# A change to a kernel

A Trainium2 kernel in raw Bass. Each change is traced through the code before it is run; then its result is given, and at the end why.

## The inputs

From the reference program:

~~~python
kernel_name = 'mk_decoder_postln_d2_seqx_r8_a44d4e'
~~~

The reference program's inputs, by name, type and shape:

~~~text
x: float32 [32, 128, 128]
ctx_1024: float32 [32, 128, 128]
mask_BxS2_bk0: bool [32, 128]
mask_Bx1xSxS2_ik1: int32 [32, 1, 128, 128]
L0_attn_Wk: float32 [128, 128]
L0_attn_Wv: float32 [128, 128]
L0_attn_Wr: float32 [128, 128]
L0_attn_Wo: float32 [128, 128]
L0_attn_spatial_decay: float32 [128]
L0_attn_spatial_first: float32 [128]
L0_attn_mix_k: float32 [128]
L0_attn_mix_v: float32 [128]
L0_attn_mix_r: float32 [128]
L0_xattn_sa_wq: float32 [128, 1024]
L0_xattn_sa_wk: float32 [128, 1024]
L0_xattn_sa_wv: float32 [128, 1024]
L0_xattn_sa_wo: float32 [1024, 128]
L0_xattn_sa_bo: float32 [128]
L0_xattn_ca_wq: float32 [128, 1024]
L0_xattn_ca_wk: float32 [128, 1024]
L0_xattn_ca_wv: float32 [128, 1024]
L0_xattn_ca_wo: float32 [1024, 128]
L0_xattn_ca_bo: float32 [128]
L0_xattn_ln1_g: float32 [128]
L0_xattn_ln1_b: float32 [128]
L0_xattn_ln2_g: float32 [128]
L0_xattn_ln2_b: float32 [128]
L0_xattn_ln3_g: float32 [128]
L0_xattn_ln3_b: float32 [128]
L0_xattn_fc1_w: float32 [128, 512]
L0_xattn_fc1_b: float32 [512]
L0_xattn_fc2_w: float32 [512, 128]
L0_xattn_fc2_b: float32 [128]
L0_ffn_norm_weight: float32 [128]
L0_ffn_gate_w: float32 [8, 128]
L0_ffn_w1: float32 [8, 256, 128]
L0_ffn_b1: float32 [8, 256]
L0_ffn_w2: float32 [8, 128, 256]
L0_ffn_b2: float32 [8, 128]
L1_attn_Wq: float32 [128, 128]
L1_attn_bq: float32 [128]
L1_attn_Wk: float32 [128, 128]
L1_attn_bk: float32 [128]
L1_attn_Wv: float32 [128, 128]
L1_attn_bv: float32 [128]
L1_attn_Wo: float32 [128, 128]
L1_attn_bo: float32 [128]
L1_xattn_Wq: float32 [128, 128]
L1_xattn_bq: float32 [128]
L1_xattn_Wk: float32 [128, 128]
L1_xattn_bk: float32 [128]
L1_xattn_Wv: float32 [128, 128]
L1_xattn_bv: float32 [128]
L1_xattn_Wo: float32 [128, 128]
L1_ffn_gate_w: float32 [8, 128]
L1_ffn_w1: float32 [8, 128, 448]
L1_ffn_w2: float32 [8, 448, 128]
L1_ffn_w3: float32 [8, 128, 448]
~~~

## The kernel

This version passes the check below. Parts that the changes do not touch are left out, as marked.

~~~python
from contextlib import ExitStack
import concourse.bass as bass
from concourse import mybir
F32 = mybir.dt.float32
BF16 = mybir.dt.bfloat16
ALU = mybir.AluOpType
ACT = mybir.ActivationFunctionType
AX = mybir.AxisListType
B, T, D = 32, 128, 128
NB = 4
NIT = B // NB
W = NB * T
# ... lines 13 to 39 left out
def build(nc, ins, out):
    ctx = ExitStack()
    with ctx:
# ... lines 43 to 46 left out
        bank = [ctx.enter_context(nc.psum_tensor(f"bank{i}", [128, BANK], F32)) for i in range(8)]
# ... lines 48 to 102 left out
        mask8 = [[m.bitcast(mybir.dt.uint8) for m in pair] for pair in mask32]
# ... lines 104 to 127 left out
        class rk:
# ... lines 129 to 133 left out
            exps = signal("rk_exps", "act")
# ... lines 135 to 137 left out
            res_sum = signal("rk_res_sum", "dve")
# ... lines 139 to 141 left out
        class at:
# ... lines 143 to 148 left out
            v_sb = sem("at_v_sb")
            scores = sem("at_scores")
            maxes = sem("at_maxes")
            probs = sem("at_probs")
# ... lines 153 to 159 left out
            res_sum = sem("at_res_sum")
# ... lines 161 to 165 left out
        class ff:
# ... lines 167 to 172 left out
            res_sum = sem("ff_res_sum")
# ... lines 174 to 201 left out
        class l1:
# ... lines 203 to 206 left out
            turned = sem("l1_turned")
# ... lines 208 to 211 left out
            scores = sem("l1_scores")
            maxes = sem("l1_maxes")
            probs = sem("l1_probs")
# ... lines 215 to 220 left out
            v_sb = sem("l1_v_sb")
            out_ready = sem("l1_out_ready")
            xb_sb = sem("l1_xb_sb")
            res_sum = sem("l1_res_sum")
            stats = sem("l1_stats")
            normed = sem("l1_normed")
        class lx:
# ... lines 228 to 230 left out
            turned = sem("lx_turned")
# ... lines 232 to 236 left out
            v_sb = sem("lx_v_sb")
            scores = sem("lx_scores")
# ... lines 239 to 243 left out
            res_sum = sem("lx_res_sum")
            stats = sem("lx_stats")
            normed = sem("lx_normed")
        class g1:
# ... lines 248 to 252 left out
            exps = sem("g1_exps")
# ... lines 254 to 346 left out
        def rwkv_pe(pe):
# ... lines 348 to 360 left out
            def back(n, s):
                pe.wait_ge(rk.gated, done(n, 1, 1))
                pe.wait_ge(rk.res_sum, done(n, 1, 0))
# ... lines 364 to 368 left out
        def rwkv_act(act):
            def front(n, s):
# ... lines 371 to 382 left out
                nc.scalar.activation(flat(rk_er[s]), bank[3 + 3 * s][:, :], ACT.Exp, scale=-1.0)\
                    .then_inc(rk.exps, 1)
# ... lines 385 to 387 left out
        def rwkv_dve(dve):
            def front(n, s):
                pass
            def back(n, s):
                dve.wait_ge(rk.exps, done(n, 1, 1))
# ... lines 393 to 410 left out
                tt(res[:].rearrange("p b d -> p (b d)"), bank[7][:, :], X4[:, n, :], ALU.add)\
                    .then_inc(rk.res_sum, 1)
# ... lines 413 to 436 left out
        def softmax_pe(pe, stage, n, scores, vaug, probs, probsT_sb, heads, headsT, wo, dh, wring, hook=None):
            nt = HEADS * dh // 128
            for step, g_s, g_t, g_v, b_ot, b_wo in steps():
                if g_s is not None:
                    pe.wait_ge(stage.probs, done(n, NG, g_s - 1))
                    scores(g_s)
# ... lines 443 to 450 left out
                if g_t is not None:
                    pe.wait_ge(stage.probs, done(n, NG, g_t + 1))
                    pe.wait_ge(stage.probsT_sb, done(n, NG, g_t - 1))
                    for h in range(GH):
                        last = nc.tensor.transpose(bank[PT_BANK + g_t % 2][:, h * T:(h + 1) * T],
                                                   probs[g_t % 2][:, h, :], ident[:])
# ... lines 457 to 484 left out
        def softmax_act(act, stage, n, nmax, probs, probsT_sb, hook=None):
            def exps(g):
                act.wait_ge(stage.maxes, done(n, NG, g + 1))
                act.wait_ge(stage.probsT, done(n, NG, g - 1))
                for h in range(GH):
                    last = nc.scalar.activation(probs[g % 2][:, h, :], bank[S_BANK + g % 2][:, h * T:(h + 1) * T],
                                                ACT.Exp, bias=nmax[:, g % 4, h:h + 1])
                last.then_inc(stage.probs, 1)
            for step, g_s, g_t, g_v, b_ot, b_wo in steps():
                if g_s is not None:
                    exps(g_s)
# ... lines 496 to 502 left out
        def softmax_dve(dve, stage, n, nmax, recip, heads, headsT, dh, out_per, xb_, hook=None):
            nt = HEADS * dh // 128
            used = 0
            for step, g_s, g_t, g_v, b_ot, b_wo in steps():
                if g_s is not None:
                    dve.wait_ge(stage.scores, done(n, NG, g_s + 1))
# ... lines 509 to 560 left out
        UNITS = 2 * B
        def need(eng, s, count):
            if count > 0:
                eng.wait_ge(s, count)
# ... lines 565 to 570 left out
        def attention_pe(pe):
            def values(u):
                need(pe, at.xT_sb, u + 1)
                return w_att[unit(u)[0]], at_xT[u % 2][:, 0, :], at_xT[u % 2][:, unit(u)[0], :]
            def project(step, place, u, piece):
                (wq, wk, _, _), xT, cT = values(u)
                o = ring(step, place)
                for j in range(4):
                    t = 4 * (piece % 2) + j
                    w, src = ((wq, xT), (wk, cT))[piece // 2]
                    last = nc.tensor.matmul(o[:, j * T:(j + 1) * T], w[:, t * 128:(t + 1) * 128], src,
                                            start=True, stop=True)
                last.then_inc(at.qk_ready, 1)
            def value(step, place, u, j):
                (_, _, wv, _), _, cT = values(u)
# ... lines 586 to 593 left out
            def weigh(step, place, u, half):
                need(pe, at.probsT_sb, 4 * u + 2 * half + 2)
                need(pe, at.v_sb, 2 * u + half + 1)
# ... lines 597 to 604 left out
            def score(u, pair):
                b = unit(u)[1]
                for odd in range(2):
                    p = odd * DH0
                    nc.tensor.matmul(bank[2 * pair + odd][:, :].rearrange("p (h t) -> p h t", h=GH),
                                     onerow[p:p + DH0, :],
                                     keymask[p:p + DH0, b * T:(b + 1) * T].unsqueeze(1).to_broadcast([DH0, GH, T]),
                                     start=True, stop=False, skip_group_check=True)
                for h in range(GH):
                    for odd in range(2):
                        p, t = odd * DH0, 4 * pair + h
                        last = nc.tensor.matmul(bank[2 * pair + odd][:, h * T:(h + 1) * T], at_q[u % 2][p:p + DH0, t, :],
                                                at_k[u % 2][p:p + DH0, t, :], start=False, stop=(h == GH - 1),
                                                skip_group_check=True)
                last.then_inc(at.scores, 1)
# ... lines 620 to 628 left out
            def output(step, place, u):
                wo = w_att[unit(u)[0]][3]
                need(pe, at.heads_sb, 2 * u + 2)
                for t in range(NT0):
                    last = nc.tensor.matmul(ring(step, place)[:, 0:D], at_headsT[:, t, :], wo[:, t * D:(t + 1) * D],
                                            start=(t == 0), stop=(t == NT0 - 1))
                last.then_inc(at.out_ready, 1)
            for u in range(-2, UNITS + 1):
                now, nxt, old, far = 0 <= u < UNITS, 0 <= u + 1 < UNITS, 0 <= u - 1, u + 2 < UNITS
                if old:
                    need(pe, at.v_sb, 2 * min(u, UNITS - 1) + 1)
                    need(pe, at.res_sum, u - 1)
# ... lines 641 to 643 left out
                if now:
                    need(pe, at.q_low_sb, u + 1)
                    need(pe, at.qk_sb, 3 * u + 3)
                    need(pe, at.probs, 4 * u - 2)
                    score(u, 0)
                    need(pe, at.probs, 4 * u)
                    score(u, 1)
                if old:
                    need(pe, at.v_sb, 2 * min(u, UNITS - 1) + 2)
                    output(u, 2, u - 1)
                if nxt:
                    need(pe, at.xT_sb, min(u + 2, UNITS))
                    project(u, 3, u + 1, 0)
                    need(pe, at.heads_sb, 2 * u - 1)
                    if u == 0:
                        need(pe, at.v_sb, 2)
                    project(u, 4, u + 1, 1)
                if now:
                    need(pe, at.heads_sb, 2 * u)
                    turn(u, 5, u, 0)
                if nxt:
                    need(pe, at.res_sum, u)
                    project(u, 6, u + 1, 2)
                if now:
                    need(pe, at.q_low_sb, min(u + 1, UNITS - 1) + 1)
                    turn(u, 7, u, 1)
                if nxt:
                    need(pe, at.qk_sb, 3 * (u + 1) + 1)
                    project(u, 8, u + 1, 3)
                if now:
# ... lines 674 to 678 left out
                if now:
# ... lines 680 to 687 left out
        def attention_act(act):
            def exps(u, g):
                act.wait_ge(at.maxes, 4 * u + g + 1)
                need(act, at.probsT, 4 * u - 4 + g + 1)
                for h in range(GH):
                    last = nc.scalar.activation(at_probs[:, g, h, :], bank[g][:, h * T:(h + 1) * T], ACT.Exp,
                                                bias=at_nmax[:, g, h:h + 1], accum_out=at_den[:, g, h:h + 1])
                last.then_inc(at.probs, 1)
            def project(step, place, u, piece):
                act.wait_ge(at.qk_ready, 4 * u + piece + 1)
                dst = (at_q, at_k)[piece // 2][u % 2][:, 4 * (piece % 2):4 * (piece % 2) + 4, :]
                if u >= 2:
                    act.wait_ge(at.scores, 2 * (u - 1))
                nc.scalar.activation(dst.rearrange("p t n -> p (t n)"), ring(step, place)[:, :], ACT.Copy,
                                     scale=DH0 ** -0.5 if piece < 2 else 1.0).then_inc(at.qk_sb, 1)
            def turned(step, place, u, g):
                act.wait_ge(at.probsT, 4 * u + g + 1)
                need(act, at.pv, 2 * u)
                nc.scalar.activation(at_probsT[:, g, :, :].rearrange("p h t -> p (h t)"), ring(step, place)[:, :],
                                     ACT.Copy).then_inc(at.probsT_sb, 1)
            for u in range(-2, UNITS + 1):
                now, nxt, far = 0 <= u < UNITS, 0 <= u + 1 < UNITS, u + 2 < UNITS
                if now:
                    exps(u, 0)
                    exps(u, 1)
                    exps(u, 2)
                if nxt:
                    project(u, 4, u + 1, 1)
                if now:
                    turned(u, 5, u, 0)
                    exps(u, 3)
                if nxt:
                    project(u, 6, u + 1, 2)
                if now:
                    turned(u, 7, u, 1)
                if nxt:
                    project(u, 8, u + 1, 3)
                if now:
                    turned(u, 9, u, 2)
                    turned(u, 11, u, 3)
# ... lines 728 to 732 left out
        def attention_dve(dve):
# ... lines 734 to 738 left out
            def greatest(u, g):
                dve.wait_ge(at.scores, 2 * u + g // 2 + 1)
                nc.vector.tensor_reduce(at_nmax[:, g, :], bank[g][:, :].rearrange("p (h t) -> p h t", h=GH),
                                        AX.X, ALU.max, negate=True).then_inc(at.maxes, 1)
            def scale(u, g):
                dve.wait_ge(at.probs, 4 * u + g + 1)
# ... lines 745 to 749 left out
            def project(step, place, u):
                dve.wait_ge(at.qk_ready, 4 * u + 1)
                if u >= 2:
                    dve.wait_ge(at.scores, 2 * (u - 1))
                nc.vector.tensor_scalar(at_q[u % 2][:, 0:4, :].rearrange("p t n -> p (t n)"), ring(step, place)[:, :],
                                        DH0 ** -0.5, None, ALU.mult).then_inc(at.q_low_sb, 1)
            def value(step, place, u, j):
                dve.wait_ge(at.v_ready, 2 * u + j + 1)
                nc.vector.tensor_copy(at_v[u % 2][:, j * 512:(j + 1) * 512], ring(step, place)[:, :])\
                    .then_inc(at.v_sb, 1)
            for u in range(-2, UNITS + 1):
                now, nxt, old = 0 <= u < UNITS, 0 <= u + 1 < UNITS, 0 <= u - 1
# ... lines 762 to 765 left out
                if now:
                    for g in range(4):
                        greatest(u, g)
                if now:
                    scale(u, 0)
                if old:
                    dve.wait_ge(at.out_ready, u)
                    dve.wait_ge(at.xb_sb, u)
                    nc.vector.tensor_tensor(at_res[s], ring(u, 2)[:, 0:D], at_xb[s], ALU.add).then_inc(at.res_sum, 1)
                if nxt:
                    project(u, 3, u + 1)
# ... lines 777 to 779 left out
                if now:
# ... lines 781 to 784 left out
                if now:
# ... lines 786 to 796 left out
        def attention_pool(pool):
            def biased(u):
                a, b = unit(u)
                need(pool, at.res_sum, u - 1)
                if a == 1:
                    pool.wait_ge(at.affine, b + 1)
                nc.gpsimd.tensor_tensor(at_xb[u % 2], (X, H)[a][:, b, :], rows[("sa_bo", "ca_bo")[a]][:, :], ALU.add)\
                    .then_inc(at.xb_sb, 1)
            biased(0)
            biased(1)
            for u in range(UNITS):
# ... lines 808 to 818 left out
                if u + 2 < UNITS:
                    biased(u + 2)
# ... lines 821 to 893 left out
        def tail0_pe(pe):
# ... lines 895 to 899 left out
            def ff_up(g, t):
                if t == 0:
                    need(pe, m0.init, g - 1)
                    need(pe, ff.res_sum, g)
# ... lines 904 to 920 left out
            def logits(g):
                pe.wait_ge(g0.tT_sb, g + 1)
                pe.wait_ge(ff.res_sum, min(g + 1, NIT - 1) + 1)
# ... lines 924 to 1029 left out
        def tail0_dve(dve):
# ... lines 1031 to 1049 left out
            def residual(g):
                dve.wait_ge(ff.down, g + 1)
                dve.wait_ge(ff.xb_sb, g + 1)
                nc.vector.tensor_tensor(flat4(ff_res), bank[7][:, :], flat4(ff_xb), ALU.add).then_inc(ff.res_sum, 1)
                dve.drain()
                measure(dve, ff_site, ff_res).then_inc(ff.stats, 1)
# ... lines 1056 to 1099 left out
            for n in range(-2, NIT + 1):
                first, second, now = n + 2 < NIT, 0 <= n + 1 < NIT, 0 <= n < NIT
                if now:
# ... lines 1103 to 1108 left out
                if now:
# ... lines 1110 to 1112 left out
                if now:
                    acc(n * E0 + 1)
                    acc(n * E0 + 2)
                if first:
                    residual(n + 2)
                if now:
# ... lines 1119 to 1121 left out
                if now:
# ... lines 1123 to 1127 left out
                if now:
# ... lines 1129 to 1131 left out
                if now:
                    acc(n * E0 + 6)
                if first:
                    outer_normal(n + 2)
        def tail0_pool(pool):
            for n in range(-2, NIT + 1):
                first = n + 2 < NIT
                if first:
                    need(pool, ff.res_sum, n + 2)
                    nc.gpsimd.tensor_tensor(ff_xb, by4(H4[:, n + 2, :]), row4("fc2_b"), ALU.add).then_inc(ff.xb_sb, 1)
                if n >= 1:
                    pool.wait_ge(m0.stats, n)
                    root(pool, m0_site, m0_site.mv[:, :, 1], lneps).then_inc(m0.rstd, 1)
                if first:
                    pool.wait_ge(ff.stats, n + 3)
                    root(pool, ff_site, ff_site.mv[:, :, 1], lneps).then_inc(ff.rstd, 1)
                    pool.wait_ge(ff.normed, n + 3)
                    nc.gpsimd.tensor_tensor(ff_res, ff_res, row4("ln3_g"), ALU.mult)
                    pool.drain()
                    nc.gpsimd.tensor_tensor(ff_res, ff_res, row4("ln3_b"), ALU.add).then_inc(ff.affine, 1)
                    pool.wait_ge(ff.sum_stats, n + 3)
                    root(pool, sum_site, sum_site.mv[:, :, 1], lneps).then_inc(ff.sum_rstd, 1)
                    pool.wait_ge(g0.stats, n + 3)
                    root(pool, g0_site, g0_sq, rmseps).then_inc(g0.rstd, 1)
                pool.drain()
        r = Room()
        QUAD = 4
        HD = DH1 // 2
        l1_plain = r.take(4, D)
        l1_turn = r.take(2, D)
        l1_trig = r.take(4, T)
        l1_bias = r.take(4)
        l1_slot = r.take(QUAD)
        l1_wturned = r.take(2, D)
        l1_ones = r.take(QUAD, 4 * DH1)
        l1_xT = [r.take(T) for _ in range(3)]
        l1_half = [r.take(2, 2, T) for _ in range(2)]
        l1_qk = [r.take(2, T) for _ in range(2)]
        l1_kblk = [r.take(QUAD, T) for _ in range(2)]
        l1_v = [r.take(QUAD, D) for _ in range(3)]
        l1_probs = [r.take(QUAD, QUAD, T) for _ in range(2)]
        l1_probsT = [r.take(QUAD, QUAD, T) for _ in range(2)]
        l1_nmax = [r.take(QUAD, QUAD) for _ in range(2)]
        l1_recip = r.take(T)
        l1_headsT = r.take(D)
        l1_xb = [r.take(D) for _ in range(2)]
        l1_res = [r.take(D) for _ in range(2)]
        l1_stats = r.take(6)
        l1_mv = [r.take(2) for _ in range(2)]
        l1_var = r.take(1)
        l1_rstd = [r.take(1) for _ in range(2)]
        QKV = 3 * D
        TURNED_ON_DVE = 2
        def ring1(b, g):
            return bank[4 + (4 * b + g) % 2]
        def turned1(eng, b, g):
            if b < 0:
                return
            if g == TURNED_ON_DVE:
                eng.wait_ge(l1.probsT_dve, b + 1)
            else:
                eng.wait_ge(l1.probsT_act, 3 * b + (0, 1, None, 2)[g] + 1)
        l1_spots = [bass.AP(v.tensor, v.offset, [v.ap[0], [D + DH1, QUAD], [QUAD * DH1, QUAD], [1, DH1]])
                    for v in l1_v]
        def attn1_pe(pe):
            def tables():
                pe.wait_ge(l1.tables, 1)
                for k in range(4):
                    nc.tensor.transpose(bank[4][:, k * T:(k + 1) * T], l1_plain[:, k, :], ident[:])
                for k in range(2):
                    last = nc.tensor.transpose(bank[5][:, k * T:(k + 1) * T], l1_turn[:, k, :], ident[:])
                last.then_inc(l1.tables_ready, 1)
            def tokens(t):
                need(pe, l1.v_sb, min(t, B - 1) + 1)
                need(pe, l1.res_sum, t - 1)
                need(pe, l1.xT_sb, min(t + 3, B))
                nc.tensor.transpose(bank[7][:, 0:T], X[:, t + 3, :], ident[:]).then_inc(l1.turned, 1)
            def project(b):
                xT = l1_xT[b % 3]
                pe.wait_ge(l1.xT_sb, b + 1)
                need(pe, l1.turned_halves, b)
# ... lines 1213 to 1222 stand in the diff
                                            start=True, stop=True)
                last.then_inc(l1.scores, 1)
            def turn(b, g):
                pe.wait_ge(l1.probs, QUAD * b + g + 1)
                turned1(pe, b - (g < 2), (g - 2) % 4)
                for h in range(QUAD):
                    last = nc.tensor.transpose(ring1(b, g)[:, h * T:(h + 1) * T], l1_probs[b % 2][:, g, h, :], ident[:])
                last.then_inc(l1.probsT, 1)
            def weigh(b):
# ... lines 1232 to 1238 stand in the diff
                            w = weights[:, s, 32 * j:32 * j + 32] if k else l1_ones[:, s, :]
                            last = nc.tensor.matmul(bank[7][32 * j:32 * j + 32, (1 - k) * T:(2 - k) * T], w,
                                                    l1_probsT[b % 2][:, j, s, :], start=(s == 0), stop=(s == QUAD - 1),
                                                    skip_group_check=True)
                last.then_inc(l1.pv, 1)
            def output(t):
                if 1 <= t <= B:
                    pe.wait_ge(l1.heads_sb, t)
                    nc.tensor.matmul(bank[7][:, 0:D], l1_headsT, w_l1[:, QKV:QKV + D], start=True, stop=True)\
                        .then_inc(l1.out_ready, 1)
                if 0 <= t + 1 < B:
                    if t < 1:
                        pe.wait_ge(l1.xT_sb, t + 4)
                    nc.tensor.matmul(bank[7][:, D:2 * D], l1_xT[(t + 1) % 3], w_l1[:, 2 * D:3 * D],
                                     start=True, stop=True).then_inc(l1.v, 1)
# ... lines 1254 to 1279 stand in the diff
                act.wait_ge(l1.maxes, QUAD * b + g + 1)
                need(act, l1.probsT, QUAD * (b - 2) + g + 1)
                for h in range(QUAD):
                    last = nc.scalar.activation(l1_probs[b % 2][:, g, h, :], bank[g][:, h * T:(h + 1) * T], ACT.Exp,
                                                bias=l1_nmax[b % 2][:, g, h:h + 1])
                last.then_inc(l1.probs, 1)
            def turned(b, g):
                act.wait_ge(l1.probsT, QUAD * b + g + 1)
                need(act, l1.pv, b - 1)
                nc.scalar.activation(l1_probsT[b % 2][:, g, :, :].rearrange("p h t -> p (h t)"), ring1(b, g)[:, :],
                                     ACT.Copy).then_inc(l1.probsT_act, 1)
            def tokens(t):
                act.wait_ge(l1.turned, t + 4)
# ... lines 1293 to 1313 stand in the diff
                dve.wait_ge(l1.probsT, QUAD * b + TURNED_ON_DVE + 1)
                need(dve, l1.pv, b - 1)
                nc.vector.tensor_copy(l1_probsT[b % 2][:, TURNED_ON_DVE, :, :].rearrange("p h t -> p (h t)"),
                                      ring1(b, TURNED_ON_DVE)[:, :]).then_inc(l1.probsT_dve, 1)
            def rope(b):
                dve.wait_ge(l1.qk, b + 1)
                need(dve, l1.kblk, b - 1)
                for k in range(4):
                    last = nc.vector.scalar_tensor_tensor(l1_half[b % 2][:, k // 2, k % 2, :],
                                                          bank[6][:, k * T:(k + 1) * T], l1_bias[:, k:k + 1],
                                                          l1_trig[:, k, :], ALU.add, ALU.mult)
                last.then_inc(l1.turned_halves, 1)
            def heads(b):
                dve.wait_ge(l1.pv, b + 1)
                need(dve, l1.out_ready, b)
                nc.vector.reciprocal(l1_recip, bank[7][:, T:2 * T])
                dve.drain()
                nc.vector.tensor_tensor(l1_headsT, bank[7][:, 0:T], l1_recip, ALU.mult).then_inc(l1.heads_sb, 1)
            def values(b):
                dve.wait_ge(l1.v, b + 1)
                need(dve, l1.pv, b - 2)
                src, bias = (ap.rearrange("p (j s d) -> p s j d", j=QUAD, s=QUAD)
                             for ap in (bank[7][:, D:2 * D], rows["l1_bqkv"][:, 2 * D:3 * D]))
                nc.vector.tensor_tensor(l1_spots[b % 3], src, bias, ALU.add).then_inc(l1.v_sb, 1)
            def residual(b):
                dve.wait_ge(l1.out_ready, b + 1)
                dve.wait_ge(l1.v, min(b + 3, B))
# ... lines 1341 to 1346 stand in the diff
                nc.vector.bn_aggr(l1_mv[b % 2], l1_stats).then_inc(l1.stats, 1)
            bias = rows["l1_bqkv"]
            halves = [ap.rearrange("p (h g d) -> p h g d", g=2, d=HD) for ap in
                      (bias[:, 0:D], bias[:, D:2 * D], l1_plain[:, 1, :], l1_plain[:, 3, :], l1_turn[:, 1, :])]
            cos_, sin_ = (ap[:, 0:HD].unsqueeze(1).to_broadcast([128, HEADS, HD]) for ap in (cosr, sinr))
            nc.vector.tensor_copy(l1_plain[:, 0, :], bias[:, 0:D])
            nc.vector.tensor_copy(l1_plain[:, 2, :], bias[:, D:2 * D])
            cos2 = l1_turn[:, 0, :].rearrange("p (h g d) -> p h g d", g=2, d=HD)
            for g in range(2):
                nc.vector.tensor_copy(halves[2][:, :, g, :], halves[0][:, :, 1 - g, :])
                nc.vector.tensor_copy(halves[3][:, :, g, :], halves[1][:, :, 1 - g, :])
                nc.vector.tensor_copy(cos2[:, :, g, :], cos_)
                last = nc.vector.tensor_scalar(halves[4][:, :, g, :], sin_, 1.0 if g else -1.0, None, ALU.mult)
            last.then_inc(l1.tables, 1)
            nc.vector.tensor_reduce(l1_slot, headmask[:, :].rearrange("p (i s) -> p s i", s=QUAD), AX.X, ALU.max)
            for v in l1_v:
                nc.vector.memset(v, 0.0)
            dve.wait_ge(l1.tables_ready, 1)
            for k in range(4):
                nc.vector.tensor_copy(l1_bias[:, k:k + 1], bank[4][:, k * T:k * T + 1])
                nc.vector.tensor_scalar(l1_trig[:, k, :], bank[5][:, (k % 2) * T:(k % 2 + 1) * T],
                                        DH1 ** -0.5 if k < 2 else 1.0, None, ALU.mult)
            for k in range(QUAD):
                nc.vector.memset(l1_ones[:, k, :], 0.0)
            dve.drain()
            for k in range(QUAD):
# ... lines 1373 to 1403 stand in the diff
                                        l1_slot[:, :].unsqueeze(2).to_broadcast([128, QUAD, T]), ALU.mult)\
                    .then_inc(l1.kblk, 1)
            def inv(b):
                pool.wait_ge(l1.stats, b + 1)
                nc.gpsimd.tensor_tensor(l1_var, l1_mv[b % 2][:, 1:2], lneps[:, 0:1], ALU.add)
                pool.drain()
                nc.gpsimd.tensor_tensor(l1_rstd[b % 2], l1_var, half[:, 0:1], ALU.pow)
# ... lines 1411 to 1423 stand in the diff
        lx_xcm = [r.take(3, T) for _ in range(4)]
        lx_mi = [r.take(NB, T).bitcast(mybir.dt.int32) for _ in range(2)]
        lx_mf = [r.take(NB, T) for _ in range(2)]
        lx_q = [r.take(QUADS, T) for _ in range(2)]
        lx_k = [r.take(T) for _ in range(2)]
        lx_v = [r.take(QUADS, D) for _ in range(4)]
        lx_w = [r.take(QUADS, QUADS, T) for _ in range(2)]
        lx_headsT = r.take(D)
        lx_res = [r.take(D) for _ in range(2)]
        lx_stats = r.take(6)
        lx_mv = [r.take(2) for _ in range(2)]
        lx_var = r.take(1)
        lx_rstd = [r.take(1) for _ in range(2)]
        lx_slot = r.take(QUADS)
        lx_spots = [bass.AP(v.tensor, v.offset, [v.ap[0], [D + DH1, QUADS], [QUADS * DH1, QUADS], [1, DH1]])
                    for v in lx_v]
        def attnx_pe(pe):
            def turn(b):
                pe.wait_ge(lx.mask_f, b // NB + 1)
                need(pe, lx.turned_sb, b)
                for k, src in enumerate((X[:, b, :], C[:, b, :], lx_mf[(b // NB) % 2][:, b % NB, :])):
                    last = nc.tensor.transpose(bank[4][:, k * T:(k + 1) * T], src, ident[:])
                last.then_inc(lx.turned, 1)
            def project(b):
                xT, cT = lx_xcm[b % 4][:, 0, :], lx_xcm[b % 4][:, 1, :]
                pe.wait_ge(lx.turned_sb, b + 1)
                need(pe, lx.q_sb, b)
                need(pe, lx.v_sb, b)
                nc.tensor.matmul(bank[5][:, 0:D], cT, w_l1x[:, 2, :], start=True, stop=True)
                nc.tensor.matmul(bank[5][:, D:D + T], w_l1x[:, 0, :], xT, start=True, stop=True).then_inc(lx.vq, 1)
            def key(b):
                pe.wait_ge(lx.turned_sb, b + 1)
                need(pe, lx.heads_sb, b - 2)
                need(pe, lx.k_sb, b)
                nc.tensor.matmul(bank[7][:, T:2 * T], w_l1x[:, 1, :], lx_xcm[b % 4][:, 1, :], start=True, stop=True)\
                    .then_inc(lx.k, 1)
            def score(b):
                pe.wait_ge(lx.q_sb, b + 1)
                pe.wait_ge(lx.k_sb, b + 1)
                need(pe, lx.silu, QUADS * b)
                for i in range(QUADS):
                    p = 32 * i
                    last = nc.tensor.matmul(bank[i][:, :], lx_k[b % 2][p:p + 32, :],
                                            lx_q[b % 2][p:p + 32, :, :].rearrange("p s t -> p (s t)"),
                                            start=True, stop=True)
                last.then_inc(lx.scores, 1)
            def weigh(b):
                pe.wait_ge(lx.masked, QUADS * (b + 1))
                pe.wait_ge(lx.v_sb, b + 1)
                need(pe, lx.heads_sb, b)
                need(pe, lx.k_sb, min(b + 3, B))
                for s in range(QUADS):
                    for j in range(QUADS):
                        last = nc.tensor.matmul(bank[7][32 * j:32 * j + 32, 0:T], lx_v[b % 4][:, s, 32 * j:32 * j + 32],
                                                lx_w[b % 2][:, j, s, :], start=(s == 0), stop=(s == QUADS - 1),
                                                skip_group_check=True)
                last.then_inc(lx.pv, 1)
            def output(b):
                pe.wait_ge(lx.heads_sb, b + 1)
                need(pe, lx.res_sum, b)
                nc.tensor.matmul(bank[6][:, 0:D], lx_headsT, w_l1x[:, 3, :], start=True, stop=True)\
                    .then_inc(lx.out_ready, 1)
            for t in range(-3, B + 1):
                if t >= 1:
                    weigh(t - 1)
                if 0 <= t + 2 < B:
                    project(t + 2)
                if t + 3 < B:
                    turn(t + 3)
                if 0 <= t + 1 < B:
                    score(t + 1)
                if t >= 1:
                    output(t - 1)
                if 0 <= t + 2 < B:
                    key(t + 2)
        def attnx_act(act):
            def keys(b):
                act.wait_ge(lx.k, b + 1)
                need(act, lx.scores, b - 1)
                nc.scalar.activation(lx_k[b % 2], bank[7][:, T:2 * T], ACT.Identity, bias=cols["l1x_bk"][:, 0:1])\
                    .then_inc(lx.k_sb, 1)
            def silu(b, i):
                act.wait_ge(lx.scores, b + 1)
# ... lines 1507 to 1513 left out
            def turned(b):
                act.wait_ge(lx.turned, b + 1)
                need(act, lx.masked, QUADS * (b - 3))
                nc.scalar.activation(lx_xcm[b % 4].rearrange("p k t -> p (k t)"), bank[4][:, 0:3 * T], ACT.Copy)\
                    .then_inc(lx.turned_sb, 1)
            for t in range(-3, B + 1):
                now = 0 <= t < B
                if now:
# ... lines 1522 to 1525 left out
                if t + 3 < B:
                    turned(t + 3)
                if 0 <= t + 2 < B:
                    keys(t + 2)
        def attnx_dve(dve):
            def values(b):
                dve.wait_ge(lx.vq, b + 1)
                need(dve, lx.pv, b - 3)
                src, bias = (ap.rearrange("p (j s d) -> p s j d", j=QUADS, s=QUADS)
                             for ap in (bank[5][:, 0:D], rows["l1x_bv"][:, :]))
                nc.vector.tensor_tensor(lx_spots[b % 4], src, bias, ALU.add).then_inc(lx.v_sb, 1)
            def queries(b):
                dve.wait_ge(lx.vq, b + 1)
                need(dve, lx.scores, b - 1)
# ... lines 1540 to 1548 left out
            def residual(b):
                dve.wait_ge(lx.out_ready, b + 1)
                need(dve, lx.normed, b - 1)
                nc.vector.tensor_tensor(lx_res[b % 2], bank[6][:, 0:D], X[:, b, :], ALU.add).then_inc(lx.res_sum, 1)
                dve.drain()
                nc.vector.bn_stats(lx_stats, lx_res[b % 2])
                dve.drain()
                nc.vector.bn_aggr(lx_mv[b % 2], lx_stats).then_inc(lx.stats, 1)
# ... lines 1557 to 1560 left out
            for t in range(-2, B + 1):
                now = 0 <= t < B
                if now:
                    for i in range(QUADS):
                        mask(t, i)
                if t >= 1:
                    residual(t - 1)
                if 0 <= t + 2 < B:
                    values(t + 2)
                    queries(t + 2)
        def attnx_pool(pool):
            def mask(n):
                pool.wait_ge((lx.mask_in_even, lx.mask_in_odd)[n % 2], 16 * (n // 2 + 1))
                need(pool, lx.turned, NB * (n - 1))
# ... lines 1575 to 1736 left out
        def tail1_act(act):
# ... lines 1738 to 1757 left out
            def turned(b, src):
                act.wait_ge(m1.outT, b + 1)
                need(act, m1.y, b - 1)
                nc.scalar.activation(m1_out[b % 2][0:CROWS, :, :].rearrange("p c d -> p (c d)"), src[0:CROWS, 0:NCH * D],
                                     ACT.Copy).then_inc(m1.six_read, 1)
# ... lines 1763 to 1765 left out
            nc.scalar.activation(probs1, g1_shifted, ACT.Exp).then_inc(g1.exps, 1)
            for b in range(NB1):
                dispatched(b)
            for n in range(NIT1):
                for e in range(E1):
                    for t in range(FT1):
# ... lines 1772 to 1774 left out
                        if n >= 1 and 0 <= b < NB1:
                            turned(NB1 * (n - 1) + b, bank[6])
# ... lines 1777 to 1782 left out
            for b in range(NB1):
                turned(NB1 * LAST + b, (bank[6], bank[0], bank[1])[b % 3])
        def tail1_dve(dve):
# ... lines 1786 to 1790 left out
            def route():
# ... lines 1792 to 1796 left out
                dve.wait_ge(g1.exps, 1)
# ... lines 1798 to 1828 left out
            def residual(b, src):
                dve.wait_ge(m1.y, b + 1)
                nc.vector.tensor_tensor(m1_res[:, b % NB1, :], src[:, 0:D], X[:, b, :], ALU.add)\
                    .then_inc(m1.seven_read, 1)
            def stats_(j):
                h = NB * (j % 2)
                dve.drain()
                measure(dve, m1_site[j % 2], m1_res[:, h:h + NB, :]).then_inc(m1.stats, 1)
# ... lines 1837 to 1850 left out
            for n in range(NIT1):
                for e in range(E1):
                    for t in range(FT1):
# ... lines 1854 to 1865 left out
                        if n >= 1 and 0 <= b - 1 < NB1:
                            residual(NB1 * (n - 1) + b - 1, bank[7])
                        if n >= 1 and b - 1 in (NB, NB1):
                            stats_(2 * (n - 1) + (b - 1) // NB1)
# ... lines 1870 to 1880 left out
            for b in range(NB1):
                residual(NB1 * LAST + b, (bank[7], bank[2])[b % 2])
                if b % NB == NB - 1:
                    stats_(2 * LAST + b // NB)
# ... lines 1885 to 1887 left out
        def tail1_pool(pool):
# ... lines 1889 to 1894 left out
            def inv(j):
                pool.wait_ge(m1.stats, j + 1)
                root(pool, m1_site[j % 2], m1_site[j % 2].mv[:, :, 1], lneps).then_inc(m1.rstd, 1)
# ... lines 1898 to 1901 left out
            for n in range(NIT1 + 1):
                if n >= 1:
                    inv(2 * (n - 1))
                    inv(2 * (n - 1) + 1)
# ... lines 1906 to 2153 left out
~~~

## The check

Each version is built for the chip and then run in the instruction-level simulator with its race detector on. The run must end, and the outputs must be finite and agree with the reference within bounds. A version can fail by a data race, a semaphore race, a deadlock, NaN or inf, wrong values, a read of memory that it has not written, or a refusal by the build. The simulator fills memory that was never written with NaN and refuses most reads of bytes that still belong to an earlier tile.

## Change 1, to the kernel above

~~~diff
--- before.py
+++ after.py
@@ -1213,10 +1213,10 @@
                 for k, w in enumerate((w_l1[:, 0:D], l1_wturned[:, 0, :], w_l1[:, D:2 * D], l1_wturned[:, 1, :])):
                     last = nc.tensor.matmul(bank[6][:, k * T:(k + 1) * T], w, xT, start=True, stop=True)
                 last.then_inc(l1.qk, 1)
-            def score(b, pair):
+            def score(b):
                 pe.wait_ge(l1.kblk, b + 1)
-                need(pe, l1.probs, QUAD * (b - 1) + 2 * pair + 2)
-                for i in (2 * pair, 2 * pair + 1):
+                need(pe, l1.probs, QUAD * b)
+                for i in range(QUAD):
                     p = 32 * i
                     last = nc.tensor.matmul(bank[i][:, :], l1_qk[b % 2][p:p + 32, 0, :],
                                             l1_kblk[b % 2][p:p + 32, :, :].rearrange("p s t -> p (s t)"),
@@ -1232,7 +1232,8 @@
                 turned1(pe, b, TURNED_ON_DVE)
                 turned1(pe, b, 3)
                 pe.wait_ge(l1.xT_sb, min(b + 4, B - 1) + 1)
-                pe.wait_ge(l1.v_sb, b + 1)
+                pe.wait_ge(l1.v_sb, min(b + 2, B))
+                need(pe, l1.res_sum, b)
                 for k, weights in enumerate((None, l1_v[b % 3])):
                     for s in range(QUAD):
                         for j in range(QUAD):
@@ -1254,26 +1255,23 @@
             tables()
             pe.wait_ge(l1.tables_sb, 1)
             pe.wait_ge(l1.tables_w, 1)
-            for t in range(-3, B + 1):
+            for t in range(-3, B + 2):
                 now = 0 <= t < B
                 if now:
-                    score(t, 1)
-                if t >= 1:
+                    score(t)
+                if 1 <= t <= B:
                     turn(t - 1, 3)
+                output(t - 1)
+                if 0 <= t + 2 < B:
+                    project(t + 2)
                 if t + 3 < B:
                     tokens(t)
-                if 0 <= t + 2 < B:
-                    project(t + 2)
                 if now:
                     turn(t, 0)
-                if t >= 1:
+                if 1 <= t <= B:
                     weigh(t - 1)
                 if now:
                     turn(t, 1)
-                if 0 <= t + 1 < B:
-                    score(t + 1, 0)
-                output(t)
-                if now:
                     turn(t, 2)
         def attn1_act(act):
             def exps(b, g):
@@ -1293,21 +1291,21 @@
                 nc.scalar.activation(l1_xT[(t + 3) % 3], bank[7][:, 0:T], ACT.Copy).then_inc(l1.xT_sb, 1)
             for t in range(-3, B + 1):
                 now = 0 <= t < B
-                if now:
-                    exps(t, 0)
                 if t >= 1:
                     turned(t - 1, 3)
+                if now:
+                    exps(t, 0)
+                    exps(t, 1)
                 if t + 3 < B:
                     tokens(t)
                 if now:
-                    exps(t, 1)
                     turned(t, 0)
                     exps(t, 2)
+                    exps(t, 3)
                     turned(t, 1)
-                    exps(t, 3)
         def attn1_dve(dve):
             def greatest(b, g):
-                dve.wait_ge(l1.scores, 2 * b + g // 2 + 1)
+                dve.wait_ge(l1.scores, b + 1)
                 nc.vector.tensor_reduce(l1_nmax[b % 2][:, g, :], bank[g][:, :].rearrange("p (h t) -> p h t", h=QUAD),
                                         AX.X, ALU.max, negate=True).then_inc(l1.maxes, 1)
             def turned(b):
@@ -1341,6 +1339,7 @@
                 dve.wait_ge(l1.xb_sb, b + 1)
                 need(dve, l1.normed, b - 1)
                 nc.vector.tensor_tensor(l1_res[b % 2], bank[7][:, 0:D], l1_xb[b % 2], ALU.add).then_inc(l1.res_sum, 1)
+            def stats_(b):
                 dve.drain()
                 nc.vector.bn_stats(l1_stats, l1_res[b % 2])
                 dve.drain()
@@ -1373,31 +1372,32 @@
                 last = nc.vector.memset(l1_ones[:, k, DH1 * k:DH1 * (k + 1)], 1.0)
             last.then_inc(l1.tables_sb, 1)
             dve.drain()
-            for t in range(-2, B + 1):
+            for t in range(-2, B + 2):
                 now = 0 <= t < B
-                if t >= 1:
-                    turned(t - 1)
+                if now:
+                    greatest(t, 0)
+                    greatest(t, 1)
+                    values(t)
+                if t >= 2:
+                    residual(t - 2)
                 if now:
                     greatest(t, 2)
                     greatest(t, 3)
+                if t >= 2:
+                    stats_(t - 2)
                 if 0 <= t + 2 < B:
                     rope(t + 2)
-                if t >= 1:
+                if 1 <= t <= B:
                     heads(t - 1)
-                if 0 <= t + 1 < B:
-                    greatest(t + 1, 0)
-                    greatest(t + 1, 1)
-                if t >= 1:
-                    residual(t - 1)
-                if 0 <= t + 1 < B:
-                    values(t + 1)
+                if now:
+                    turned(t)
         def attn1_pool(pool):
             def biased(b):
                 need(pool, l1.res_sum, b - 1)
                 nc.gpsimd.tensor_tensor(l1_xb[b % 2], X[:, b, :], rows["l1_bo"][:, :], ALU.add).then_inc(l1.xb_sb, 1)
             def keys(b):
                 pool.wait_ge(l1.turned_halves, b + 1)
-                need(pool, l1.scores, 2 * (b - 1))
+                need(pool, l1.scores, b - 1)
                 nc.gpsimd.tensor_tensor(l1_qk[b % 2], l1_half[b % 2][:, :, 0, :], l1_half[b % 2][:, :, 1, :], ALU.add)
                 pool.drain()
                 nc.gpsimd.tensor_tensor(l1_kblk[b % 2], l1_qk[b % 2][:, 1, :].unsqueeze(1).to_broadcast([128, QUAD, T]),
@@ -1411,13 +1411,13 @@
                 pool.drain()
                 nc.gpsimd.tensor_scalar(X[:, b, :], l1_res[b % 2], l1_mv[b % 2][:, 0:1], l1_rstd[b % 2][:, 0:1],
                                         ALU.subtract, ALU.mult).then_inc(l1.normed, 1)
-            for t in range(-2, B + 1):
+            for t in range(-2, B + 2):
+                if t >= 2:
+                    inv(t - 2)
                 if 0 <= t + 2 < B:
                     keys(t + 2)
-                if 0 <= t + 1 < B:
-                    biased(t + 1)
-                if t >= 1:
-                    inv(t - 1)
+                if 0 <= t < B:
+                    biased(t)
             pool.drain()
         r = Room()
         QUADS = 4
~~~

### Trace

**Step 1, the hunks in order.**
- `score(b)`: one call writes banks 0-3, waits `probs >= 4b`, and gives one `scores` increment per batch.
- `weigh`: the `v_sb` wait becomes `min(b+2, B)`, and a `res_sum >= b` wait is added.
- PE loop: runs -3..B+1. Order is score(t), turn(t-1,3), output(t-1), project(t+2), tokens(t), turn(t,0), weigh(t-1), turn(t,1), turn(t,2).
- ACT loop: order is turned(t-1,3), exps 0, exps 1, tokens(t), turned(t,0), exps 2, exps 3, turned(t,1).
- DVE: `greatest` waits `scores >= b+1`, `stats_` is split from `residual`, and the loop runs -2..B+1 in a new order.
- Pool: `keys` waits `scores >= b-1`. Order is inv(t-2), keys(t+2), biased(t), up to B+1.

**Step 2, score banks and counts.** Does any waiter still count in pairs? `score(b)` leaves `scores = b+1`; `greatest` waits b+1 and `keys(b)` waits b-1, meaning score(b-2) has finished with `l1_qk[b%2]` and `l1_kblk[b%2]`. Both printed waiters agree. Banks 0-3 are overwritten after `probs >= 4b`, so all four exps of b-1 have read. Each exps waited on its `maxes`, so the DVE reads are over too. That chain also frees `l1_nmax`. ACT and DVE do not meet in one bank, since exps(b,g) waits `maxes >= 4b+g+1`.

**Step 3, bank 7, the first trips.** Columns 0:128 take tokens, output and heads; columns 128:256 take v and the row sums.
- t=-3,-2,-1: tokens write 0:T, each after the previous copy (`xT_sb >= min(t+3,B)` = 0,1,2).
- t=0: output(-1) waits `xT_sb >= 3` and writes v(0). tokens(0) waits `v_sb >= 1`, after values(0).
- t=1: output(0) has no heads wait. Could v(1) meet ACT reading tokens(0)? `if t < 1: pe.wait_ge(l1.xT_sb, t + 4)` gives 4, which is that copy. values(0) was finished before tokens(0). weigh(0) waits `xT_sb >= 5` and `v_sb >= 2`, so v(1) is out before the row sums land on it.

**Step 4, bank 7, middle trip t=10.** output(9) waits `heads_sb >= 9`, so heads(8) has read both halves, then writes out(8) and v(10). DVE values(10) waits `v >= 11`; residual(8) waits `out_ready >= 9` and `v >= min(11,32)`, so neither reads while PE writes. tokens(10) waits `v_sb >= 11`, `res_sum >= 9` and `xT_sb >= 13`: both DVE reads are over. weigh(9) waits `xT_sb >= 14`, `v_sb >= 11`, `res_sum >= 9`. heads(9) waits `pv >= 10`, and the next PE write to bank 7 waits `heads_sb >= 10`. Each handover has a wait.

**Step 5, bank 7, the end.** Tokens stop after t=28, so weigh must protect out and v itself. At t=29 weigh(28) waits `v_sb >= 30` (v(29) read) and `res_sum >= 28` (out(27) read). t=31: `v_sb >= 32`, `res_sum >= 30`. t=32: output(31) writes out(30) only; residual(30) waits `v >= 32`, reached; weigh(31) waits `res_sum >= 31`. t=33: output(32) waits `heads_sb >= 32` and writes out(31), read by residual(31) in DVE's added trip. The added weigh waits carry this stretch.

**Step 6, xT ring of three.** ACT tokens(t) overwrites xT(t). Has v(t) read it? output(t-1) now comes before tokens(t) on PE, and matmuls complete in program order according to the Trainium skill's TensorE page. `turned >= t+4` on ACT therefore follows v(t) and the older project(t). project(t+2) reads xT(t+2) under `xT_sb >= t+3`. Its bank 6 is guarded by `turned_halves >= t+2`.

**Step 7, ring banks 4 and 5.** turn(t,0) uses bank 4 and waits for turned(t-1,2) on DVE; turn(t,1) uses bank 5 after turned(t-1,3); turn(t,2) follows turned(t,0); turn(t,3) follows turned(t,1). ACT still emits 3, then 0, 1, so `probsT_act` counts 3t, 3t+1, 3t+2 match the table `(0, 1, None, 2)`. The `l1_probsT` slot for t is written after `pv >= t-1`, thus after weigh(t-2). Slot reuse of `l1_probs` keeps `probsT >= 4(b-2)+g+1`.

**Step 8, other buffers.**
- `l1_v[t%3]`: values waits `pv >= t-2`, weigh(t-3) done.
- `l1_headsT`: heads(t-1) waits `out_ready >= t-1`, the previous output read.
- `l1_xb`: biased(t) waits `res_sum >= t-1`, and residual(t-2) has read that slot.
- `l1_res`, `l1_mv`: residual(t-2) waits `normed >= t-3`, inv(t-4) done, before `stats_` rewrites mv.
- `stats_` opens with `dve.drain()`, and the greatest calls between write only `l1_nmax`. The read of fresh `l1_res` is thus fenced.
- X[b] is normalised at Pool trip b+2; tokens(b-3) and biased(b) read it earlier. inv begins with a stats wait and holds drains.
- `l1_half`: rope(b) waits `kblk >= b-1`.
No new operand touches PSUM from Pool.

**Step 9, deadlock at t=10.** PE score(10) needs `kblk >= 11` from Pool trip 8 and `probs >= 40` from ACT trip 9. turn(9,3) needs turned(9,1), ACT's last work of trip 9. output(9) needs heads(8), DVE trip 9. DVE then gets greatest 0 and 1, values(10) (v is up), residual(8) (xb from Pool trip 8). PE tokens(10) is released; ACT passes turned(9,3), exps 0, 1 and tokens. rope(12) needs project(12), issued before tokens. PE turn(10,0) needs turned(9) from DVE trip 9, weigh(9) needs ACT's turned(9,3) and tokens, heads(9) follows. turn(10,2) needs turned(10,0) and exps(10,2), both before anything ACT awaits from turn(10,1). DVE turned(10) comes last, as turn(10,2) does. Pool inv(8) needs stats(8), which depends on no Pool work of trip 10. keys(12) needs `scores >= 11`, already given. No cycle.

**Step 10, start and finish.** At t=-2 and -1, project, rope and keys serve batches 0 and 1. ACT ends at t=32 with turned(31,3). At t=33 PE has only output, DVE residual and stats, Pool inv(31). Every batch gets each call once. The hand-over between phases is in left-out lines and is not judged.

**Step 11, weighing.** The riskiest new access is weigh(t-1) writing bank 7 over v(t) and out(t-2) when tokens have stopped. It is closed by `pe.wait_ge(l1.v_sb, min(b + 2, B))` and `need(pe, l1.res_sum, b)`. No fault survived; a pass is expected.

Verdict before the run: it passes the check (chance of passing: 93 in 100).

### Result

The version passed the check. It also gave the right result on a Trainium2 chip.

## Why change 1 passed

A near version failed with a data race:

~~~text
PsumBankConflict: PSUM bank conflict (core 0): PE WRITE(bank7) and the earlier DVE READ(bank7) both use PSUM bank 7, partitions 0-31, and nothing orders them: the earlier instruction is DVE instruction #2836 and engine PE is only synchronized with DVE instructions through #2833.
Prior Instruction I-27232 : DVE TensorTensor wait:S[l1_normed]>=26 out=[dt.float32@work_set+15016:[[18000, 128], [1, 128]]] in=[dt.float32@bank7_set:[[512, 128], [1, 128]], dt.float32@work_set+14760:[[18000, 128], [1, 128]]] op=AluOpType.add  update:S[l1_res_sum]++1
[cut]
~~~

From that version to this one:

~~~diff
--- before.py
+++ after.py
@@ -1233,5 +1233,6 @@
                 turned1(pe, b, 3)
                 pe.wait_ge(l1.xT_sb, min(b + 4, B - 1) + 1)
-                pe.wait_ge(l1.v_sb, b + 1)
+                pe.wait_ge(l1.v_sb, min(b + 2, B))
+                need(pe, l1.res_sum, b)
                 for k, weights in enumerate((None, l1_v[b % 3])):
                     for s in range(QUAD):
~~~

The tightest place is bank 7 once `tokens` has stopped. Until t=28, `tokens(t)` waits for `v_sb` and `res_sum` before `weigh(t-1)` writes. At t=29 it is gone, so `weigh(28)` must wait for both DVE reads itself: `pe.wait_ge(l1.v_sb, min(b + 2, B))` gives 30 and `need(pe, l1.res_sum, b)` gives 28.

The near version has neither; it waited only for `v_sb >= 29`. Its message names a DVE add reading bank 7 with `wait:S[l1_normed]>=26` and updating `l1_res_sum`. That is `residual(27)`, since `need(dve, l1.normed, b - 1)` gives 26. The PE write is not named; it is likely `weigh(28)`, whose j=0 matmuls write partitions 0-31. "Through #2833" with the residual at #2836 likely leaves `values(29)` unordered too.

The kernel before the change was safe with the short wait. There DVE issued `turned(28)` at trip 29, after `residual(27)` and `values(29)`, so `turned1(pe, b, TURNED_ON_DVE)` covered both reads. The change moves `turned(t)` to the end of trip t, ahead of them.

The deciding rule, from the message: a PE write and a DVE read of one bank's partitions need an order. The Trainium skill's PSUM page calls such an overlap a hardware error. The near version's chip behaviour is not run.

The trace in hindsight. The forecast was right. Step 5 decided it: it ran t=29 to 33 without `tokens` and found `weigh(28)` waiting for `v_sb >= 30` and `res_sum >= 28`, exactly the order the near version lacked. Step 5 did not say why the old short wait had sufficed, namely the old place of DVE `turned`. Step 10 left the hand-over between phases unjudged, because those lines are left out; the pass settles it for the simulator and the chip run gave the right result. The pass also settles the deadlock question of step 9.

To carry over. When a software pipeline's order on an engine is changed, find which bank reads an unrelated wait used to cover through that engine's order, and recheck them in the last trips, where a guarding call such as `tokens` no longer runs.
